# A change to a kernel

A Trainium2 kernel in raw Bass. Each change is traced through the code before it is run; then its result is given, and at the end why.

## The inputs

The reference program's inputs, by name, type and shape:

~~~text
L0_attn_x: float32 [8, 512, 256]
L0_attn_Wq: float32 [256, 2048]
L0_attn_bq: float32 [2048]
L0_attn_Wk: float32 [256, 512]
L0_attn_bk: float32 [512]
L0_attn_Wv: float32 [256, 512]
L0_attn_bv: float32 [512]
L0_attn_Wo: float32 [2048, 256]
L0_attn_bo: float32 [256]
L0_ffn_weight: float32 [256, 256]
L0_ffn_bias: float32 [256]
L0_ffn_ln_gamma: float32 [256]
L0_ffn_ln_beta: float32 [256]
~~~

## The kernel

This version passes the check below. Parts that the changes do not touch are left out, as marked.

~~~python
from contextlib import ExitStack
import numpy as np
import concourse.bass as bass
from concourse import mybir
F32 = mybir.dt.float32
F32R = mybir.dt.float32r
BF16 = mybir.dt.bfloat16
ALU = mybir.AluOpType
ACT = mybir.ActivationFunctionType
AX = mybir.AxisListType
P = 128
BATCHES, SEQ, E = 8, 512, 256
NQ, NKV, HD = 16, 4, 128
WINDOW = 64
ROPE_BASE = 10000.0
LN_EPS = 1e-5
Q_EPS = 1e-5
MASKED = -1e30
GROUP = NQ // NKV
CHUNK = WINDOW
BLOCKS = SEQ // P
EC = E // P
UNITS = NKV * BLOCKS
HALF = HD // 2
COLUMNS = (NQ, NKV, NKV, EC, EC)
TENSOR = """
    K1c Q4c
    S0c O13p W14p T15p
# ... lines 29 to 44 left out
VECTOR = """
# ... lines 46 to 60 left out
    max14c probsT12c V00n add_Q1i Q2n inv14c heads12c probsT13c Q3n
    max15c add_Q2i add_Q3i V01n inv15c
"""
SCALAR = """
    heads13p probsT14p K1c Q4c heads14p probsT15p w8f
    exp0c Q5c mask2c
    exp1c V10c probsT0c heads15p Q6c mask3c Q7c heads0c probsT1c
    exp2c K2c Q8c mask4c heads1c probsT2c YT0p
    exp3c Q9c mask5c heads2c w9f w0i V11c probsT3c
    exp4c mask6c
    exp5c YT1p heads3c mask7c probsT4c Q10c Q11c
    exp6c heads4c probsT5c mask8c K3c
    exp7c w1i heads5c probsT6c mask9c YT0n Q12c
    exp8c heads6c mask10c probsT7c YT1n Q13c w2i Q14c
    exp9c heads7c probsT8c mask11c Q15c
    exp10c heads8c probsT9c XT0n w3i w4i XT1n w5i w6i mask12c w7i
    exp11c heads9c probsT10c mask13c K0n Q0n
    exp12c heads10c probsT11c mask14c Q1n V00n
    exp13c heads11c mask15c probsT12c Q2n
    exp14c heads12c probsT13c Q3n mask0n V01n
    exp15c mask1n
"""
GPSIMD = """
    K1c Q4c
    probs0c Q5c scale0p norm0p
    probs1c Q6c Q7c
    probs2c K2c scale1p Q8c
    probs3c norm1p bias0p Q9c scale0n
    probs4c scale1n bias1p half0i
    probs5c norm0n Q10c Q11c
    probs6c K3c residual0c bias0n
    probs7c norm1n Q12c bias1n
    probs8c ascale0n anorm0n Q13c Q14c
    probs9c ascale1n anorm1n Q15c
    probs10c
    probs11c K0n
    probs12c Q0n
    probs13c Q1n Q2n
    probs14c Q3n
    probs15c
"""
SYNC = """
    load0c stage8i stage9f store0p store1p shift1c shift0n
"""
def steps(table):
    found = []
    for step in table.split():
        name = step[:-1].rstrip("0123456789")
        index = step[len(name):-1]
        found.append((name, (int(index[0]), int(index[1])) if name == "V" else int(index or 0), PART[step[-1]]))
    return found
PART = {"p": "prev", "c": "cur", "n": "next", "i": "prologue", "f": "first"}
JOB_KINDS = ("K", "Q", "V", "YT", "FO", "XT")
class Phase:
    def __init__(self, name, b):
        self.name, self.b, self.parts = name, b, PARTS[name]
    def has(self, part):
        return part in self.parts
    def steps(self, table):
        return [x for x in steps(table) if x[2] in (*self.parts, self.name)]
    def unit(self, x):
        return UNITS * (self.b + {"prev": -1, "cur": 0, "next": 1}[x[2]]) + x[1]
PARTS = {
# ... lines 124 to 129 left out
ORDER = list(PARTS)
MIDDLES = BATCHES - 2
ALL_JOBS = [x for x in steps(TENSOR) if x[0] in JOB_KINDS]
NORMS = [("norm2", 0, "prev"), ("norm2", 1, "prev"), ("norm1", 0, "next"), ("norm1", 1, "next"),
         ("norm_attn", 0, "next"), ("norm_attn", 1, "next")]
class Tally:
    def __init__(self, items, weight):
        self.items, self.weight = items, weight
    def in_pass(self, name):
        return sum(self.weight(x) for x in self.items if x[2] in PARTS[name])
    def start(self, phase):
        n = sum(self.in_pass(name) * (MIDDLES if name == "middle" else 1)
                for name in ORDER[:ORDER.index(phase.name)])
        return n + (phase.b - 1) * self.in_pass("middle") if phase.name == "middle" else n
    def before(self, phase, item):
        held = [x for x in self.items if x[2] in phase.parts]
        return self.start(phase) + sum(self.weight(x) for x in held[:held.index(item)])
    def after(self, phase, item):
        return self.before(phase, item) + self.weight(item)
    def parity(self, phase, item):
        assert self.in_pass("middle") % 2 == 0
        return self.before(Phase(phase.name, 1), item) % 2
def of(*kinds):
    return lambda x: int(x[0] in kinds)
BANKED = Tally(ALL_JOBS, lambda x: 1)
BY_KIND = {kind: Tally(ALL_JOBS, of(kind)) for kind in ("V", "YT", "FO", "XT")}
ROPED = Tally(ALL_JOBS, of("Q", "K"))
VALUES = BY_KIND["V"]
FFN_IN = BY_KIND["YT"]
FFN_OUT = BY_KIND["FO"]
XN = BY_KIND["XT"]
Y_HALVES = Tally(ALL_JOBS, of("YT", "XT"))
SHIFTS = Tally(ALL_JOBS, lambda x: int(x[0] == "V" and x[1][1] == 1))
BIASED = {part: Tally(ALL_JOBS, lambda x, part=part: int(x[0] == "YT" and x[2] == part)) for part in ("prev", "next")}
NORMED = Tally(NORMS, lambda x: 1)
def last_in_bank(phase, x):
    earlier = {"first": "prologue", "middle": "first", "last": "first", "epilogue": "last"}
    held = [y for y in ALL_JOBS if y[2] in phase.parts]
    if phase.name in earlier:
        held = [y for y in ALL_JOBS if y[2] in PARTS[earlier[phase.name]]] + held
    at = len(held) - 1 - held[::-1].index(x)
    if at < 2:
        return None, None
    was, between = held[at - 2], held[at - 1]
    tally = ROPED if was[0] in ("Q", "K") else BY_KIND[was[0]]
    return was, tally.before(phase, x) - tally.weight(between)
def block_kernel(nc, x, wq, wk, wv, wo, ffn_wT, columns, rows, rope_tables, mask, ident, out):
    x_t = x.rearrange("b (k p) e -> b p k e", p=P)
    out_t = out.rearrange("b (k p) e -> b p k e", p=P)
    with ExitStack() as ctx:
        def sb(name, shape, dt=F32):
            return ctx.enter_context(nc.sbuf_tensor(name, shape, dt))
        def psum(name, shape, dt=F32):
            return ctx.enter_context(nc.psum_tensor(name, shape, dt))
        def sem(name):
            return ctx.enter_context(nc.semaphore(name))
        wq_s = sb("wq_s", [P, 2, EC, NQ * HD], F32R)
        wk_s = sb("wk_s", [P, 2, EC, NKV * HD], F32R)
# ... lines 188 to 198 left out
        probs = sb("probs", [P, 2, 4, P])
        probsT = sb("probsT", [P, 2, 2, GROUP * CHUNK], F32R)
        headsT = sb("headsT", [P, 2, GROUP, 2, CHUNK], F32R)
        neg_max = sb("neg_max", [P, 2, 4])
        row_sum = sb("row_sum", [P, 2, 4])
        inv_sum = sb("inv_sum", [P, 2, 4])
        rope_cos = sb("rope_cos", [P, 2, SEQ])
        rope_sin = sb("rope_sin", [P, 2, SEQ])
        rope_t = sb("rope_t", [P, 2, SEQ])
        cos_t, sin_t = rope_t[:, 0, :], rope_t[:, 1, :]
        x_in = sb("x_in", [P, BLOCKS, E])
        x_mid = sb("x_mid", [P, BLOCKS, E])
        x_res = sb("x_res", [P, BLOCKS, E])
        y = sb("y", [P, 2, E])
# ... lines 213 to 216 left out
        columns_s = sb("columns_s", [P, sum(COLUMNS)])
        bq_s, bk_s, bv_s, gamma_s, beta_s = (columns_s[:, sum(COLUMNS[:i]):sum(COLUMNS[:i + 1])]
                                             for i in range(len(COLUMNS)))
        parts = sb("parts", [P, BLOCKS, 6])
        stats = sb("stats", [P, BLOCKS, 2])
        minus_mean = sb("minus_mean", [P, BLOCKS])
        tmp = sb("tmp", [P, BLOCKS])
        rstd = sb("rstd", [P, BLOCKS])
        minus_half = sb("minus_half", [P, BLOCKS])
        minus_one = sb("minus_one", [P, BLOCKS])
        thr = sb("thr", [P, 4])
        scores_p = [psum(f"scores_p{i}", [P, 4, P]) for i in range(2)]
        probsT_p = psum("probsT_p", [P, 4, P])
        heads_p = psum("heads_p", [P, GROUP, 2, CHUNK])
        job_p = [psum(f"job_p{i}", [P, SEQ]) for i in range(2)]
        attn_p = [psum(f"attn_p{i}", [P, 2, E]) for i in range(2)]
        consts_in = sem("consts_in")
        tern_in = sem("tern_in")
        rows_in = sem("rows_in")
# ... lines 236 to 239 left out
        split_lo = sem("split_lo")
        v_shifted = sem("v_shifted")
        abs_summed = sem("abs_summed")
        scale_ready = sem("scale_ready")
# ... lines 244 to 257 left out
        heads_ready = sem("heads_ready")
        heads_hi = sem("heads_hi")
        heads_lo = sem("heads_lo")
        projected = sem("projected")
        attn_read = sem("attn_read")
        job_ready = sem("job_ready")
        rope_swapped = sem("rope_swapped")
        rope_cosed = sem("rope_cosed")
        rope_sined = sem("rope_sined")
        rope_added = sem("rope_added")
        v_hi = sem("v_hi")
        v_lo = sem("v_lo")
        ln_hi = sem("ln_hi")
# ... lines 271 to 278 left out
        rstd_ready = sem("rstd_ready")
        y_ready = sem("y_ready")
        biased = {part: sem(f"biased_{part}") for part in ("prev", "next")}
        res_ready = sem("res_ready")
        def quarter(w, i):
            return w.rearrange("(c p) n -> p c n", p=P)[:, :, i * SEQ:(i + 1) * SEQ]
        def heads_of(i):
            return wo.rearrange("(h d) n -> d h n", d=HD)[:, i * GROUP:(i + 1) * GROUP, :]
        def part_of(t, i):
            return [t[:, s, :, i * SEQ:(i + 1) * SEQ] for s in range(2)]
        def wo_part(i):
            return [wo_s[:, s, i * GROUP:(i + 1) * GROUP, :] for s in range(2)]
        def as_heads(t):
            return t.rearrange("p c n -> p (c n)").rearrange("p (h n) -> p h n", h=GROUP)
        stage_r = x_res[:, :, :].rearrange("p k e -> p (k e)").rearrange("p (c n) -> p c n", c=2)
        stage_p = probs[:, :, :, :].rearrange("p a k n -> p a (k n)")
        stage_q = [staging_q[:, i, :].rearrange("p (c n) -> p c n", c=2) for i in range(4)]
        PIECES = [
            (rope_cos[:, :, :], 0, quarter(wk, 0), part_of(wk_s, 0)),
            (rope_sin[:, :, :], 1, quarter(wq, 0), part_of(wq_s, 0)),
            (stage_r, 2, quarter(wv, 0), part_of(wv_s, 0)),
            (stage_p, 3, quarter(wq, 1), part_of(wq_s, 1)),
            (as_heads(stage_q[0]), 4, heads_of(0), wo_part(0)),
            (stage_q[1], 5, quarter(wq, 2), part_of(wq_s, 2)),
            (as_heads(stage_q[2]), 6, heads_of(1), wo_part(1)),
            (stage_q[3], 7, quarter(wq, 3), part_of(wq_s, 3)),
# ... lines 305 to 307 left out
        NEEDS = {"K": lambda i: 0, "V": lambda i: 2, "Q": lambda i: (1, 3, 5, 7)[i // GROUP]}
        WO_PIECE = (4, 6, 8, 9)
        def staged_before(n):
            return [i for i in range(n) if PIECES[i][1] == PIECES[n][1]]
        def passes():
            yield Phase("prologue", -1)
            yield Phase("first", 0)
            for b in range(1, BATCHES - 1):
                yield Phase("middle", b)
            yield Phase("last", BATCHES - 1)
            yield Phase("epilogue", BATCHES)
        def bank_of(phase, x):
            return job_p[BANKED.parity(phase, x)]
        def roped(x):
            kind, i, _ = x
            return q_s[(i // GROUP) % 2][:, :, i % GROUP, :] if kind == "Q" else k_s[:, i % 2, :]
        def as_roped(x, ap):
            return ap.rearrange("p (c q) -> p c q", q=CHUNK) if x[0] == "Q" else ap
        def norm_of(x):
            if x[0].startswith("a"):
                return ("norm_attn", *x[1:]), x_mid
            return (("norm2", *x[1:]), x_res) if x[2] == "prev" else (("norm1", *x[1:]), x_in)
        def variance_terms(norm):
            return (1.0, LN_EPS) if norm[0] == "norm_attn" else (1.0 + LN_EPS, LN_EPS * LN_EPS)
        def y_read_before(phase, x):
            own = ("XT" if x[0] == "anorm" else "YT", *x[1:])
            held = [z for z in Y_HALVES.items if z[2] in phase.parts and z[0] in ("YT", "XT")]
            at = held.index(own)
            return BANKED.after(phase, held[at - 1]) if at else BANKED.start(phase)
        def v_part(i, s):
            half, m = i
            width = NKV * HD // 2
            return v_s[:, s, 2 * m:2 * m + 2, half * width:(half + 1) * width]
        def flat_heads(ap):
            return ap.rearrange("p h c q -> p (h c q)")
        def xn_part(m, s):
            return xnT[:, s, :, 2 * P * m:2 * P * (m + 1)]
        block = ctx.enter_context(nc.Block())
        @block.sync
        def _(sp):
            def load_x(b, m):
                sp.dma_start(x_in[:, 2 * m:2 * m + 2, :], x_t[b][:, 2 * m:2 * m + 2, :]).then_inc(x_loaded[m], 16)
            def stage(n):
                where, s, src, _ = PIECES[n]
                if staged_before(n):
                    sp.wait_ge(split_lo, staged_before(n)[-1] + 1)
                sp.dma_start(where, src).then_inc(staged[s], 16)
            def stage_piece(_, x):
                stage(x[1])
            def load_next(phase, _):
                if phase.has("next"):
                    sp.wait_ge(ffn_added, FFN_OUT.start(phase))
                    for m in range(2):
                        load_x(phase.b + 1, m)
            def store_half(phase, x):
                m = x[1]
                sp.wait_ge(ffn_added, FFN_OUT.after(phase, ("FO", m, "prev")))
                sp.dma_start(out_t[phase.b - 1][:, 2 * m:2 * m + 2, :], x_res[:, 2 * m:2 * m + 2, :]).then_inc(out_stored, 16)
            def shift_values(phase, x):
                half = x[1]
                sp.wait_ge(v_lo, VALUES.after(phase, ("V", (half, 1), "cur" if half else "next")))
                cols = slice(half * NKV * HD // 2, (half + 1) * NKV * HD // 2)
                for s in range(2):
                    sp.dma_start(v_odd[0:CHUNK, s, :, cols].bitcast(F32),
                                 v_s[CHUNK:P, s, 0:BLOCKS - 1, cols].bitcast(F32)).then_inc(v_shifted, 16)
                    sp.dma_start(v_odd[CHUNK:P, s, :, cols].bitcast(F32),
                                 v_s[0:CHUNK, s, 1:BLOCKS, cols].bitcast(F32)).then_inc(v_shifted, 16)
            load_x(0, 0)
            sp.dma_start(ln_full[:, :, :], ffn_wT.rearrange("(c p) n -> p c n", p=P)).then_inc(tern_in, 16)
            load_x(0, 1)
            for dst, src in ((identf[:, :], ident), (columns_s[:, :], columns), (rows_s[:, :, :], rows.partition_broadcast(P))):
                sp.dma_start(dst, src).then_inc(rows_in, 16)
            for n in range(3):
                stage(n)
            for dst, src in ((rope_t[:, :, :], rope_tables), (mask_s[:, :], mask)):
                sp.dma_start(dst, src).then_inc(consts_in, 16)
            for n in range(3, 8):
                stage(n)
            for phase in passes():
                for x in phase.steps(SYNC):
                    {"load": load_next, "stage": stage_piece, "shift": shift_values, "store": store_half}[x[0]](phase, x)
            sp.wait_ge(out_stored, 2 * 16 * BATCHES)
        @block.tensor
        def _(pe):
            def three(dst, a, b, first, last, clears):
                for i, (p, q) in enumerate(((0, 0), (0, 1), (1, 0))):
                    mm = nc.tensor.matmul(dst, a(p), b(q), start=first and clears and i == 0,
                                          stop=last and i == 2, skip_group_check=True)
                return mm
            def scores(phase, x):
                u, (g, t) = phase.unit(x), divmod(x[1], BLOCKS)
                if t == 0:
                    pe.wait_ge(rope_added, ROPED.after(phase, ("Q", GROUP * g + GROUP - 1, "cur")) if g
                               else ROPED.start(phase))
                pe.wait_ge(mask_ready, u + 1)
                dst = scores_p[x[1] % 2]
                for cc in range(2):
# ... lines 405 to 411 left out
            def project(phase, x):
                u, (g, t) = phase.unit(x), divmod(x[1], BLOCKS)
                pe.wait_ge(heads_lo, u + 1)
                if phase.name == "first" and t == 0:
                    pe.wait_ge(split_lo, WO_PIECE[g] + 1)
                if g == 0 and t in (0, 2) and phase.has("prev"):
                    pe.wait_ge(attn_read, 2 * phase.b - (t == 0))
                for h in range(GROUP):
                    mm = three(attn_p[t // 2][:, t % 2, :], lambda s: headsT[:, s, h, :, :],
                               lambda s: wo_s[:, s, GROUP * g + h, :],
                               g == 0 and h == 0, g == NKV - 1 and h == GROUP - 1, t % 2 == 0)
                mm.then_inc(projected, 1)
            def values(phase, x):
                u, (g, t) = phase.unit(x), divmod(x[1], BLOCKS)
                pe.wait_ge(probsT_lo, u + 1)
                if x[1] in (0, UNITS // 2):
                    pe.wait_ge(v_shifted, 64 * (SHIFTS.after(phase, ("V", (1, 1), "cur")) if x[1]
                                                else SHIFTS.start(phase)))
                for cc in range(2):
                    c = 2 * t + cc
                    src, at = (v_s, max(c - 1, 0) // 2) if c == 0 or c % 2 else (v_odd, c // 2 - 1)
                    mm = three(heads_p[:, :, cc, :], lambda s: src[:, s, at, g * HD:(g + 1) * HD],
                               lambda s: probsT[:, s, cc, :], True, True, cc == 0)
                mm.then_inc(heads_ready, 1)
            def transpose_probs(phase, x):
                u = phase.unit(x)
                pe.wait_ge(probs_ready, u + 1)
                for k in range(4):
                    mm = nc.tensor.transpose(probsT_p[:, k, :], probs[:, x[1] % 2, k, :], identf[:, :])
                mm.then_inc(probsT_ready, 1)
            def wait_for_bank(phase, x):
                was, n = last_in_bank(phase, x)
                if was is None:
                    return
                if was[0] in ("Q", "K"):
                    pe.wait_ge(rope_cosed, n)
                elif was[0] == "V":
                    pe.wait_ge(v_lo, n)
                elif was[0] == "YT":
                    pe.wait_ge(ln_scaled, 2 * n)
                elif was[0] == "FO":
                    pe.wait_ge(ffn_added, n)
                elif was[0] == "XT":
                    pe.wait_ge(xn_lo, n)
            def job(phase, x):
                kind, i, _ = x
                bank = bank_of(phase, x)
                wait_for_bank(phase, x)
                if kind in NEEDS and phase.name in ("prologue", "first"):
                    pe.wait_ge(split_lo, NEEDS[kind](i) + 1)
                if x == ("K", 0, "next"):
                    pe.wait_ge(xn_lo, XN.after(phase, ("XT", 1, "next")))
                if kind in ("Q", "K"):
                    w = wq_s if kind == "Q" else wk_s
# ... lines 466 to 505 left out
        def _(dve):
            def split_low(_, x):
                n = x[1]
                where, _, _, dst = PIECES[n]
                dve.wait_ge(split_hi, n + 1)
                nc.vector.tensor_tensor(dst[1], where, dst[0].bitcast(F32), ALU.subtract).then_inc(split_lo, 1)
            def max_of(phase, x):
                i = x[1] % 2
                dve.wait_ge(scores_ready, phase.unit(x) + 1)
                nc.vector.tensor_reduce(neg_max[:, i, :], scores_p[i][:, :, :], AX.X, ALU.max,
                                        negate=True).then_inc(max_ready, 1)
            def invert_sums(phase, x):
                i = x[1] % 2
                dve.wait_ge(exp_ready, phase.unit(x) + 1)
                nc.vector.reciprocal(inv_sum[:, i, :], row_sum[:, i, :]).then_inc(inv_ready, 1)
            def heads_low(phase, x):
                g = x[1] // BLOCKS
                dve.wait_ge(heads_hi, phase.unit(x) + 1)
                nc.vector.scalar_tensor_tensor(
                    out=flat_heads(headsT[:, 1]), in0=flat_heads(heads_p[:, :]), scalar=bv_s[:, g:g + 1],
                    in1=flat_heads(headsT[:, 0]).bitcast(F32), op0=ALU.add, op1=ALU.subtract).then_inc(heads_lo, 1)
            def probsT_low(phase, x):
                dve.wait_ge(probsT_hi, phase.unit(x) + 1)
                nc.vector.tensor_tensor(probsT[:, 1, :, :], probsT_p[:, :, :].rearrange("p (c a) n -> p c (a n)", c=2),
                                        probsT[:, 0, :, :].bitcast(F32), ALU.subtract).then_inc(probsT_lo, 1)
            def rope_add(phase, x):
                x = (x[0].removeprefix("add_"), x[1], "next")
                r = ROPED.parity(phase, x)
                dve.wait_ge(rope_sined, ROPED.after(phase, x))
                dve.wait_ge(rope_cosed, ROPED.after(phase, x))
                nc.vector.tensor_tensor(roped(x), as_roped(x, rope_cos[:, r, :]), as_roped(x, rope_sin[:, r, :]),
                                        ALU.add).then_inc(rope_added, 1)
            def ffn_in_low(phase, x):
                x = ("YT", *x[1:])
                dve.wait_ge(ln_hi, FFN_IN.after(phase, x))
                nc.vector.tensor_tensor(lnT[:, 1, :, :], ln_full[:, :, :], lnT[:, 0, :, :].bitcast(F32),
                                        ALU.subtract).then_inc(ln_lo, 1)
            def take(phase, x):
                kind, i, part = x
                bank = bank_of(phase, x)
                halves = "p (k n) -> p k n"
                dve.wait_ge(job_ready, BANKED.after(phase, x))
                if kind in ("Q", "K"):
                    dve.wait_ge(rope_swapped, ROPED.after(phase, x))
                    n = ROPED.before(phase, x)
                    if not (phase.name == "prologue" and n < 2):
                        dve.wait_ge(rope_added, n - 1)
                    r = ROPED.parity(phase, x)
                    if x == ("K", 0, "next") and phase.name == "prologue":
                        dve.wait_ge(consts_in, 16 * 2)
                    bias = (bq_s if kind == "Q" else bk_s)[:, i:i + 1]
                    nc.vector.scalar_tensor_tensor(
                        out=rope_cos[:, r, :], in0=bank[:, :], scalar=bias, in1=cos_t,
                        op0=ALU.add, op1=ALU.mult).then_inc(rope_cosed, 1)
                if kind == "V":
                    dve.wait_ge(v_hi, VALUES.after(phase, x))
                    nc.vector.tensor_tensor(v_part(i, 1), bank[:, :].rearrange(halves, k=2), v_part(i, 0).bitcast(F32),
                                            ALU.subtract).then_inc(v_lo, 1)
                if kind == "XT":
                    dve.wait_ge(xn_hi, XN.after(phase, x))
                    nc.vector.tensor_tensor(xn_part(i, 1), bank[:, :].rearrange(halves, k=2),
                                            xn_part(i, 0).bitcast(F32), ALU.subtract).then_inc(xn_lo, 1)
                if kind == "YT":
                    if phase.name == "prologue" and i == 0:
                        dve.wait_ge(rows_in, 16 * 3)
                        dve.wait_ge(tern_ready, 1)
                    else:
                        dve.wait_ge(ln_lo, FFN_IN.before(phase, x))
                    for e in range(EC):
                        nc.vector.tensor_scalar(ln_full[:, e, :], bank[:, e * 2 * P:(e + 1) * 2 * P],
                                                gamma_s[:, e:e + 1], beta_s[:, e:e + 1],
                                                ALU.mult, ALU.add).then_inc(ln_scaled, 1)
                if kind == "FO":
                    src, dst = (x_res, x_res) if part == "prev" else (x_in, x_mid)
                    dve.wait_ge(biased[part], BIASED[part].after(phase, ("YT", i, part)))
                    if part == "next" and phase.has("cur"):
                        dve.wait_ge(res_ready, phase.b + 1)
                    nc.vector.scalar_tensor_tensor(
                        out=dst[:, 2 * i:2 * i + 2, :], in0=bank[:, :].rearrange(halves, k=2), scalar=0.5,
                        in1=src[:, 2 * i:2 * i + 2, :], op0=ALU.mult, op1=ALU.add).then_inc(ffn_added, 1)
# ... lines 586 to 602 left out
            def after_attention(phase, x):
                m = x[1]
                dve.wait_ge(projected, UNITS * phase.b - (0 if m else BLOCKS // 2))
                if m == 0:
                    dve.wait_ge(res_ready, phase.b)
                nc.vector.tensor_tensor(x_res[:, 2 * m:2 * m + 2, :], attn_p[m][:, :, :],
                                        x_res[:, 2 * m:2 * m + 2, :], ALU.add).then_inc(attn_read, 1)
# ... lines 610 to 636 left out
        def _(act):
            def split_high(_, x):
                n = x[1]
                where, s, _, dst = PIECES[n]
                act.wait_ge(staged[s], 16 * (len(staged_before(n)) + 1))
                nc.scalar.activation(dst[0], where, ACT.Copy).then_inc(split_hi, 1)
            def exp_of(phase, x):
                i = x[1] % 2
                act.wait_ge(max_ready, phase.unit(x) + 1)
                if phase.name == "first" and x[1] == 0:
                    act.wait_ge(split_lo, 4)
                for k in range(4):
                    ins = nc.scalar.activation(probs[:, i, k, :], scores_p[i][:, k, :], ACT.Exp,
                                               bias=neg_max[:, i, k:k + 1], accum_out=row_sum[:, i, k:k + 1])
                ins.then_inc(exp_ready, 1)
            def mask_bank(phase, x):
                u = phase.unit(x)
                if phase.name == "prologue":
                    act.wait_ge(consts_in, 16 * 2)
                    act.wait_ge(banks_open, x[1] + 1)
                elif not (phase.name == "first" and x[2] == "cur" and x[1] < 2):
                    act.wait_ge(exp_ready, u - 1)
                off = 0 if x[1] % BLOCKS == 0 else 2 * P
                nc.scalar.activation(scores_p[x[1] % 2][:, :, :].rearrange("p k n -> p (k n)"),
                                     mask_s[:, off:off + 4 * P], ACT.Copy).then_inc(mask_ready, 1)
            def heads_high(phase, x):
                g = x[1] // BLOCKS
                act.wait_ge(heads_ready, phase.unit(x) + 1)
                nc.scalar.activation(flat_heads(headsT[:, 0]), flat_heads(heads_p[:, :]), ACT.Identity,
                                     bias=bv_s[:, g:g + 1]).then_inc(heads_hi, 1)
            def probsT_high(phase, x):
                act.wait_ge(probsT_ready, phase.unit(x) + 1)
                nc.scalar.activation(probsT[:, 0, :, :], probsT_p[:, :, :].rearrange("p (c a) n -> p c (a n)", c=2),
                                     ACT.Copy).then_inc(probsT_hi, 1)
            def take(phase, x):
                kind, i, part = x
                bank = bank_of(phase, x)
                halves = "p (k n) -> p k n"
                act.wait_ge(job_ready, BANKED.after(phase, x))
                if kind in ("Q", "K"):
                    r = ROPED.parity(phase, x)
                    bias = (bq_s if kind == "Q" else bk_s)[:, i:i + 1]
                    if x == ("K", 0, "next") and phase.name == "prologue":
                        act.wait_ge(consts_in, 16 * 2)
                        act.wait_ge(split_lo, 2)
                    n = ROPED.before(phase, x)
                    if not (phase.name == "prologue" and n < 2):
                        act.wait_ge(rope_added, n - 1)
                    nc.scalar.activation(rope_sin[0:HALF, r, :], bank[HALF:P, :], ACT.Identity, bias=bias[HALF:P, :])
                    nc.scalar.activation(rope_sin[HALF:P, r, :], bank[0:HALF, :], ACT.Identity,
                                         bias=bias[0:HALF, :]).then_inc(rope_swapped, 1)
                if kind == "V":
                    if i[0] == 1 and phase.has("prev"):
                        act.wait_ge(heads_ready, UNITS * phase.b)
                    if i[0] == 0 and phase.has("cur"):
                        act.wait_ge(heads_ready, UNITS * phase.b + UNITS // 2)
                    nc.scalar.activation(v_part(i, 0), bank[:, :].rearrange(halves, k=2), ACT.Copy).then_inc(v_hi, 1)
                if kind == "XT":
                    nc.scalar.activation(xn_part(i, 0), bank[:, :].rearrange(halves, k=2), ACT.Copy).then_inc(xn_hi, 1)
                if kind == "YT":
                    act.wait_ge(ln_scaled, 2 * FFN_IN.after(phase, x))
                    nc.scalar.activation(lnT[:, 0, :, :], ln_full[:, :, :], ACT.Copy).then_inc(ln_hi, 1)
            for phase in passes():
                for x in phase.steps(SCALAR):
                    {"exp": exp_of, "mask": mask_bank, "heads": heads_high, "probsT": probsT_high,
                     "w": split_high}.get(x[0], take)(phase, x)
        @block.gpsimd
        def _(pool):
            def scale_of(phase, x):
                norm, _ = norm_of(x)
                half = slice(2 * x[1], 2 * x[1] + 2)
                factor, added = variance_terms(norm)
                pool.wait_ge(stats_ready, NORMED.after(phase, norm))
                nc.gpsimd.tensor_tensor(minus_mean[:, half], stats[:, half, 0], minus_one[:, half],
                                        ALU.mult).then_inc(rstd_step, 1)
                nc.gpsimd.tensor_scalar(tmp[:, half], stats[:, half, 1], factor, added, ALU.mult,
                                        ALU.add).then_inc(rstd_step, 1)
                pool.wait_ge(rstd_step, 2 * NORMED.after(phase, norm))
                nc.gpsimd.tensor_tensor(rstd[:, half], tmp[:, half], minus_half[:, half], ALU.pow).then_inc(rstd_ready, 1)
            def normalize(phase, x):
                (norm, src), m = norm_of(x), x[1]
                pool.wait_ge(rstd_ready, NORMED.after(phase, norm))
                if phase.name == "prologue" and x == ("norm", 0, "next"):
                    pool.wait_ge(scale_ready, 1)
                else:
                    pool.wait_ge(job_ready, y_read_before(phase, x))
                for k in range(2):
                    at = 2 * m + k
                    ins = nc.gpsimd.tensor_scalar(y[:, k, :], src[:, at, :], minus_mean[:, at:at + 1],
                                                  rstd[:, at:at + 1], ALU.add, ALU.mult)
                ins.then_inc(y_ready, 1)
            def normalize_probs(phase, x):
                i = x[1] % 2
                pool.wait_ge(inv_ready, phase.unit(x) + 1)
                nc.gpsimd.tensor_tensor(probs[:, i, :, :], probs[:, i, :, :],
                                        inv_sum[:, i, :].unsqueeze(2).to_broadcast([P, 4, P]),
                                        ALU.mult).then_inc(probs_ready, 1)
            def rope(phase, x):
                r = ROPED.parity(phase, x)
                if phase.name == "prologue" and x[:2] == ("K", 0):
                    pool.wait_ge(consts_in, 16 * 2)
                pool.wait_ge(rope_swapped, ROPED.after(phase, x))
                nc.gpsimd.tensor_tensor(rope_sin[:, r, :], rope_sin[:, r, :], sin_t, ALU.mult).then_inc(rope_sined, 1)
                if phase.name == "prologue":
                    return
                pool.wait_ge(rope_sined, ROPED.after(phase, x))
                pool.wait_ge(rope_cosed, ROPED.after(phase, x))
                kind, i, part = x
                g = (i // GROUP if kind == "Q" else i) + (NKV if part == "next" else 0)
                if phase.has("cur") and not (phase.name == "first" and g == 1):
                    pool.wait_ge(scores_ready, UNITS * phase.b + BLOCKS * (g - 1))
                nc.gpsimd.tensor_tensor(roped(x), as_roped(x, rope_cos[:, r, :]), as_roped(x, rope_sin[:, r, :]),
                                        ALU.add).then_inc(rope_added, 1)
            def bias_residual(phase, x):
                _, m, part = x
                buf = x_res if part == "prev" else x_in
                pool.wait_ge(y_ready, Y_HALVES.after(phase, ("YT", m, part)))
                nc.gpsimd.tensor_tensor(buf[:, 2 * m:2 * m + 2, :], buf[:, 2 * m:2 * m + 2, :],
                                        half_b.unsqueeze(1).to_broadcast([P, 2, E]), ALU.add).then_inc(biased[part], 1)
            def halve_bias(_, x):
                pool.wait_ge(rows_in, 16 * 3)
                nc.gpsimd.tensor_scalar(half_b, half_b, 0.5, None, ALU.mult).then_inc(bias_ready, 1)
                pool.wait_ge(bias_ready, 1)
            def residual(phase, _):
                if phase.has("prev"):
                    pool.wait_ge(out_stored, 2 * 16 * phase.b)
                else:
                    pool.wait_ge(split_lo, len(PIECES))
                    pool.wait_ge(ffn_added, FFN_OUT.start(phase))
                nc.gpsimd.tensor_tensor(x_res[:, :, :], x_mid[:, :, :],
                                        bo_t.unsqueeze(1).to_broadcast([P, BLOCKS, E]), ALU.add).then_inc(res_ready, 1)
            nc.gpsimd.memset(minus_half[:, :], -0.5).then_inc(power_ready, 1)
            nc.gpsimd.memset(minus_one[:, :], -1.0).then_inc(power_ready, 1)
            pool.wait_ge(power_ready, 2)
            for phase in passes():
                for x in phase.steps(GPSIMD):
                    {"probs": normalize_probs, "scale": scale_of, "ascale": scale_of,
                     "norm": normalize, "anorm": normalize, "bias": bias_residual,
                     "residual": residual, "half": halve_bias}.get(x[0], rope)(phase, x)
def constants():
    half = np.arange(HALF, dtype=np.float32)
    freqs = np.float32(1.0) / np.float32(ROPE_BASE) ** (np.float32(2.0) * half / np.float32(HD))
    angles = (np.arange(SEQ, dtype=np.float32)[:, None] * freqs[None, :]).astype(np.float32).T.astype(np.float64)
    scale = float(HD) ** -0.25
    cosT = (np.concatenate([np.cos(angles)] * 2) * scale).astype(np.float32)
    sinT = (np.concatenate([-np.sin(angles), np.sin(angles)]) * scale).astype(np.float32)
    q = np.arange(P)[:, None] % CHUNK
    key = np.arange(P)[None, :]
    windowed = (key - CHUNK <= q) & (q - (key - CHUNK) <= WINDOW)
    causal = key <= q
    mask = np.concatenate([causal] * 2 + [windowed] * 4, axis=1)
    return cosT, sinT, np.where(mask, 0.0, MASKED), np.eye(P)
def kernel(L0_attn_x, L0_attn_Wq, L0_attn_bq, L0_attn_Wk, L0_attn_bk, L0_attn_Wv, L0_attn_bv, L0_attn_Wo,
# ... lines 790 to 793 left out
    def evens_first(w):
        w = np.asarray(w)
        heads = w.reshape(*w.shape[:-1], -1, HALF, 2)
        return np.ascontiguousarray(np.swapaxes(heads, -1, -2).reshape(w.shape))
    def by_head(b):
        return np.ascontiguousarray(np.asarray(b).reshape(-1, HD).T)
# ... lines 800 to 805 left out
        "columns": np.concatenate([by_head(evens_first(L0_attn_bq)), by_head(evens_first(L0_attn_bk)),
                                   by_head(L0_attn_bv), by_head(L0_ffn_ln_gamma), by_head(L0_ffn_ln_beta)], axis=1),
        "rows": np.stack([np.asarray(L0_ffn_bias), np.asarray(L0_attn_bo)]),
        "rope_tables": np.stack([cosT, sinT], axis=1), "mask": mask.astype(ml_dtypes.bfloat16),
        "ident": eye.astype(np.float32),
    }
    nc = bacc.Bacc("TRN2", target_bir_lowering=False, num_devices=1)
    args = [nc.dram_tensor(name, a.shape, mybir.dt.from_np(a.dtype), kind="ExternalInput").ap()
            for name, a in arrays.items()]
    out = nc.dram_tensor("out", (BATCHES, SEQ, E), F32, kind="ExternalOutput").ap()
    block_kernel(nc, *args, out)
    r = run_bass_kernel_spmd(nc, [arrays], core_ids=[0])
    return r.results[0]["out"]
~~~

## The check

Each version is built for the chip and then run in the instruction-level simulator with its race detector on. The run must end, and the outputs must be finite and agree with the reference within bounds. A version can fail by a data race, a semaphore race, a deadlock, NaN or inf, wrong values, a read of memory that it has not written, or a refusal by the build. The simulator fills memory that was never written with NaN and refuses most reads of bytes that still belong to an earlier tile.

## Change 1, to the kernel above

~~~diff
--- before.py
+++ after.py
@@ -19,6 +19,7 @@
 GROUP = NQ // NKV
 CHUNK = WINDOW
 BLOCKS = SEQ // P
+ROPES = 4
 EC = E // P
 UNITS = NKV * BLOCKS
 HALF = HD // 2
@@ -65,15 +66,15 @@
     heads13p probsT14p K1c Q4c heads14p probsT15p w8f
     exp0c Q5c mask2c
     exp1c V10c probsT0c heads15p Q6c mask3c Q7c heads0c probsT1c
-    exp2c K2c Q8c mask4c heads1c probsT2c YT0p
+    exp2c norm0p K2c Q8c mask4c heads1c probsT2c YT0p
     exp3c Q9c mask5c heads2c w9f w0i V11c probsT3c
-    exp4c mask6c
+    exp4c norm1p mask6c
     exp5c YT1p heads3c mask7c probsT4c Q10c Q11c
-    exp6c heads4c probsT5c mask8c K3c
+    exp6c norm0n heads4c probsT5c mask8c K3c
     exp7c w1i heads5c probsT6c mask9c YT0n Q12c
-    exp8c heads6c mask10c probsT7c YT1n Q13c w2i Q14c
-    exp9c heads7c probsT8c mask11c Q15c
-    exp10c heads8c probsT9c XT0n w3i w4i XT1n w5i w6i mask12c w7i
+    exp8c norm1n heads6c mask10c probsT7c YT1n Q13c w2i Q14c
+    exp9c heads7c probsT8c anorm0n mask11c Q15c
+    exp10c heads8c probsT9c XT0n anorm1n w3i w4i XT1n w5i w6i mask12c w7i
     exp11c heads9c probsT10c mask13c K0n Q0n
     exp12c heads10c probsT11c mask14c Q1n V00n
     exp13c heads11c mask15c probsT12c Q2n
@@ -81,26 +82,33 @@
     exp15c mask1n
 """
 GPSIMD = """
-    K1c Q4c
-    probs0c Q5c scale0p norm0p
-    probs1c Q6c Q7c
-    probs2c K2c scale1p Q8c
-    probs3c norm1p bias0p Q9c scale0n
-    probs4c scale1n bias1p half0i
-    probs5c norm0n Q10c Q11c
-    probs6c K3c residual0c bias0n
-    probs7c norm1n Q12c bias1n
-    probs8c ascale0n anorm0n Q13c Q14c
-    probs9c ascale1n anorm1n Q15c
-    probs10c
-    probs11c K0n
-    probs12c Q0n
-    probs13c Q1n Q2n
-    probs14c Q3n
+    K1c
+    probs0c scale0p Q4c Q5c
+    probs1c Q6c
+    probs2c scale1p Q7c K2c
+    probs3c bias0p Q8c scale0n
+    probs4c scale1n bias1p Q9c half0i
+    probs5c
+    probs6c residual0c Q10c Q11c bias0n
+    probs7c bias1n K3c
+    probs8c ascale0n Q12c Q13c
+    probs9c ascale1n Q14c
+    probs10c Q15c
+    probs11c
+    probs12c K0n Q0n
+    probs13c Q1n
+    probs14c Q2n Q3n
     probs15c
 """
 SYNC = """
-    load0c stage8i stage9f store0p store1p shift1c shift0n
+    load0c K1c Q4c
+    Q5c stage9f Q6c Q7c
+    K2c Q8c
+    Q9c shift1c
+    store0p Q10c Q11c store1p
+    K3c stage8i
+    Q12c Q13c Q14c Q15c
+    K0n Q0n Q1n Q2n Q3n shift0n
 """
 def steps(table):
     found = []
@@ -146,9 +154,8 @@
         return self.start(phase) + sum(self.weight(x) for x in held[:held.index(item)])
     def after(self, phase, item):
         return self.before(phase, item) + self.weight(item)
-    def parity(self, phase, item):
-        assert self.in_pass("middle") % 2 == 0
-        return self.before(Phase(phase.name, 1), item) % 2
+    def turn(self, phase, item, buffers):
+        return self.before(phase, item) % buffers
 def of(*kinds):
     return lambda x: int(x[0] in kinds)
 BANKED = Tally(ALL_JOBS, lambda x: 1)
@@ -202,8 +209,9 @@
         neg_max = sb("neg_max", [P, 2, 4])
         row_sum = sb("row_sum", [P, 2, 4])
         inv_sum = sb("inv_sum", [P, 2, 4])
-        rope_cos = sb("rope_cos", [P, 2, SEQ])
-        rope_sin = sb("rope_sin", [P, 2, SEQ])
+        rope_raw = sb("rope_raw", [P, 2, SEQ])
+        rope_cos = sb("rope_cos", [P, ROPES, SEQ])
+        rope_sin = sb("rope_sin", [P, ROPES, SEQ])
         rope_t = sb("rope_t", [P, 2, SEQ])
         cos_t, sin_t = rope_t[:, 0, :], rope_t[:, 1, :]
         x_in = sb("x_in", [P, BLOCKS, E])
@@ -220,6 +228,7 @@
         parts = sb("parts", [P, BLOCKS, 6])
         stats = sb("stats", [P, BLOCKS, 2])
         minus_mean = sb("minus_mean", [P, BLOCKS])
+        shift = sb("shift", [P, BLOCKS])
         tmp = sb("tmp", [P, BLOCKS])
         rstd = sb("rstd", [P, BLOCKS])
         minus_half = sb("minus_half", [P, BLOCKS])
@@ -261,6 +270,7 @@
         projected = sem("projected")
         attn_read = sem("attn_read")
         job_ready = sem("job_ready")
+        rope_taken = sem("rope_taken")
         rope_swapped = sem("rope_swapped")
         rope_cosed = sem("rope_cosed")
         rope_sined = sem("rope_sined")
@@ -294,8 +304,8 @@
         stage_p = probs[:, :, :, :].rearrange("p a k n -> p a (k n)")
         stage_q = [staging_q[:, i, :].rearrange("p (c n) -> p c n", c=2) for i in range(4)]
         PIECES = [
-            (rope_cos[:, :, :], 0, quarter(wk, 0), part_of(wk_s, 0)),
-            (rope_sin[:, :, :], 1, quarter(wq, 0), part_of(wq_s, 0)),
+            (rope_cos[:, 0:2, :], 0, quarter(wk, 0), part_of(wk_s, 0)),
+            (rope_sin[:, 0:2, :], 1, quarter(wq, 0), part_of(wq_s, 0)),
             (stage_r, 2, quarter(wv, 0), part_of(wv_s, 0)),
             (stage_p, 3, quarter(wq, 1), part_of(wq_s, 1)),
             (as_heads(stage_q[0]), 4, heads_of(0), wo_part(0)),
@@ -317,7 +327,7 @@
             yield Phase("last", BATCHES - 1)
             yield Phase("epilogue", BATCHES)
         def bank_of(phase, x):
-            return job_p[BANKED.parity(phase, x)]
+            return job_p[BANKED.turn(phase, x, 2)]
         def roped(x):
             kind, i, _ = x
             return q_s[(i // GROUP) % 2][:, :, i % GROUP, :] if kind == "Q" else k_s[:, i % 2, :]
@@ -372,6 +382,15 @@
                                  v_s[CHUNK:P, s, 0:BLOCKS - 1, cols].bitcast(F32)).then_inc(v_shifted, 16)
                     sp.dma_start(v_odd[CHUNK:P, s, :, cols].bitcast(F32),
                                  v_s[0:CHUNK, s, 1:BLOCKS, cols].bitcast(F32)).then_inc(v_shifted, 16)
+            def swap_halves(phase, x):
+                n = ROPED.before(phase, x)
+                sp.wait_ge(rope_taken, n + 1)
+                if n < 2:
+                    sp.wait_ge(split_lo, 2)
+                elif n >= ROPES:
+                    sp.wait_ge(rope_added, n + 1 - ROPES)
+                for to, at in ((slice(0, HALF), slice(HALF, P)), (slice(HALF, P), slice(0, HALF))):
+                    sp.dma_start(rope_sin[to, n % ROPES, :], rope_raw[at, n % 2, :]).then_inc(rope_swapped, 16)
             load_x(0, 0)
             sp.dma_start(ln_full[:, :, :], ffn_wT.rearrange("(c p) n -> p c n", p=P)).then_inc(tern_in, 16)
             load_x(0, 1)
@@ -385,7 +404,8 @@
                 stage(n)
             for phase in passes():
                 for x in phase.steps(SYNC):
-                    {"load": load_next, "stage": stage_piece, "shift": shift_values, "store": store_half}[x[0]](phase, x)
+                    {"load": load_next, "stage": stage_piece, "shift": shift_values, "store": store_half,
+                     "K": swap_halves, "Q": swap_halves}[x[0]](phase, x)
             sp.wait_ge(out_stored, 2 * 16 * BATCHES)
         @block.tensor
         def _(pe):
@@ -444,6 +464,7 @@
                 if was is None:
                     return
                 if was[0] in ("Q", "K"):
+                    pe.wait_ge(rope_taken, n)
                     pe.wait_ge(rope_cosed, n)
                 elif was[0] == "V":
                     pe.wait_ge(v_lo, n)
@@ -530,7 +551,7 @@
                                         probsT[:, 0, :, :].bitcast(F32), ALU.subtract).then_inc(probsT_lo, 1)
             def rope_add(phase, x):
                 x = (x[0].removeprefix("add_"), x[1], "next")
-                r = ROPED.parity(phase, x)
+                r = ROPED.turn(phase, x, ROPES)
                 dve.wait_ge(rope_sined, ROPED.after(phase, x))
                 dve.wait_ge(rope_cosed, ROPED.after(phase, x))
                 nc.vector.tensor_tensor(roped(x), as_roped(x, rope_cos[:, r, :]), as_roped(x, rope_sin[:, r, :]),
@@ -546,11 +567,10 @@
                 halves = "p (k n) -> p k n"
                 dve.wait_ge(job_ready, BANKED.after(phase, x))
                 if kind in ("Q", "K"):
-                    dve.wait_ge(rope_swapped, ROPED.after(phase, x))
                     n = ROPED.before(phase, x)
-                    if not (phase.name == "prologue" and n < 2):
-                        dve.wait_ge(rope_added, n - 1)
-                    r = ROPED.parity(phase, x)
+                    if n >= ROPES:
+                        dve.wait_ge(rope_added, n + 1 - ROPES)
+                    r = ROPED.turn(phase, x, ROPES)
                     if x == ("K", 0, "next") and phase.name == "prologue":
                         dve.wait_ge(consts_in, 16 * 2)
                     bias = (bq_s if kind == "Q" else bk_s)[:, i:i + 1]
@@ -668,23 +688,31 @@
                 act.wait_ge(probsT_ready, phase.unit(x) + 1)
                 nc.scalar.activation(probsT[:, 0, :, :], probsT_p[:, :, :].rearrange("p (c a) n -> p c (a n)", c=2),
                                      ACT.Copy).then_inc(probsT_hi, 1)
+            def normalize(phase, x):
+                (norm, src), m = norm_of(x), x[1]
+                act.wait_ge(rstd_ready, 2 * NORMED.after(phase, norm))
+                if phase.name == "prologue" and x == ("norm", 0, "next"):
+                    act.wait_ge(scale_ready, 1)
+                else:
+                    act.wait_ge(job_ready, y_read_before(phase, x))
+                for k in range(2):
+                    at = 2 * m + k
+                    ins = nc.scalar.activation(y[:, k, :], src[:, at, :], ACT.Identity, bias=shift[:, at:at + 1],
+                                               scale=rstd[:, at:at + 1])
+                ins.then_inc(y_ready, 1)
             def take(phase, x):
                 kind, i, part = x
                 bank = bank_of(phase, x)
                 halves = "p (k n) -> p k n"
                 act.wait_ge(job_ready, BANKED.after(phase, x))
                 if kind in ("Q", "K"):
-                    r = ROPED.parity(phase, x)
                     bias = (bq_s if kind == "Q" else bk_s)[:, i:i + 1]
                     if x == ("K", 0, "next") and phase.name == "prologue":
-                        act.wait_ge(consts_in, 16 * 2)
-                        act.wait_ge(split_lo, 2)
+                        act.wait_ge(rows_in, 16 * 3)
                     n = ROPED.before(phase, x)
-                    if not (phase.name == "prologue" and n < 2):
-                        act.wait_ge(rope_added, n - 1)
-                    nc.scalar.activation(rope_sin[0:HALF, r, :], bank[HALF:P, :], ACT.Identity, bias=bias[HALF:P, :])
-                    nc.scalar.activation(rope_sin[HALF:P, r, :], bank[0:HALF, :], ACT.Identity,
-                                         bias=bias[0:HALF, :]).then_inc(rope_swapped, 1)
+                    if n >= 2:
+                        act.wait_ge(rope_swapped, 32 * (n - 1))
+                    nc.scalar.activation(rope_raw[:, n % 2, :], bank[:, :], ACT.Identity, bias=bias).then_inc(rope_taken, 1)
                 if kind == "V":
                     if i[0] == 1 and phase.has("prev"):
                         act.wait_ge(heads_ready, UNITS * phase.b)
@@ -699,6 +727,7 @@
             for phase in passes():
                 for x in phase.steps(SCALAR):
                     {"exp": exp_of, "mask": mask_bank, "heads": heads_high, "probsT": probsT_high,
+                     "norm": normalize, "anorm": normalize,
                      "w": split_high}.get(x[0], take)(phase, x)
         @block.gpsimd
         def _(pool):
@@ -713,18 +742,8 @@
                                         ALU.add).then_inc(rstd_step, 1)
                 pool.wait_ge(rstd_step, 2 * NORMED.after(phase, norm))
                 nc.gpsimd.tensor_tensor(rstd[:, half], tmp[:, half], minus_half[:, half], ALU.pow).then_inc(rstd_ready, 1)
-            def normalize(phase, x):
-                (norm, src), m = norm_of(x), x[1]
-                pool.wait_ge(rstd_ready, NORMED.after(phase, norm))
-                if phase.name == "prologue" and x == ("norm", 0, "next"):
-                    pool.wait_ge(scale_ready, 1)
-                else:
-                    pool.wait_ge(job_ready, y_read_before(phase, x))
-                for k in range(2):
-                    at = 2 * m + k
-                    ins = nc.gpsimd.tensor_scalar(y[:, k, :], src[:, at, :], minus_mean[:, at:at + 1],
-                                                  rstd[:, at:at + 1], ALU.add, ALU.mult)
-                ins.then_inc(y_ready, 1)
+                pool.wait_ge(rstd_ready, 2 * NORMED.before(phase, norm) + 1)
+                nc.gpsimd.tensor_tensor(shift[:, half], minus_mean[:, half], rstd[:, half], ALU.mult).then_inc(rstd_ready, 1)
             def normalize_probs(phase, x):
                 i = x[1] % 2
                 pool.wait_ge(inv_ready, phase.unit(x) + 1)
@@ -732,10 +751,10 @@
                                         inv_sum[:, i, :].unsqueeze(2).to_broadcast([P, 4, P]),
                                         ALU.mult).then_inc(probs_ready, 1)
             def rope(phase, x):
-                r = ROPED.parity(phase, x)
+                r = ROPED.turn(phase, x, ROPES)
                 if phase.name == "prologue" and x[:2] == ("K", 0):
                     pool.wait_ge(consts_in, 16 * 2)
-                pool.wait_ge(rope_swapped, ROPED.after(phase, x))
+                pool.wait_ge(rope_swapped, 32 * ROPED.after(phase, x))
                 nc.gpsimd.tensor_tensor(rope_sin[:, r, :], rope_sin[:, r, :], sin_t, ALU.mult).then_inc(rope_sined, 1)
                 if phase.name == "prologue":
                     return
@@ -771,7 +790,7 @@
             for phase in passes():
                 for x in phase.steps(GPSIMD):
                     {"probs": normalize_probs, "scale": scale_of, "ascale": scale_of,
-                     "norm": normalize, "anorm": normalize, "bias": bias_residual,
+                     "bias": bias_residual,
                      "residual": residual, "half": halve_bias}.get(x[0], rope)(phase, x)
 def constants():
     half = np.arange(HALF, dtype=np.float32)
@@ -809,7 +828,7 @@
         "rope_tables": np.stack([cosT, sinT], axis=1), "mask": mask.astype(ml_dtypes.bfloat16),
         "ident": eye.astype(np.float32),
     }
-    nc = bacc.Bacc("TRN2", target_bir_lowering=False, num_devices=1)
+    nc = bacc.Bacc("TRN2", target_bir_lowering=False, num_devices=1, dynamic_dma_scratch_size=2048)
     args = [nc.dram_tensor(name, a.shape, mybir.dt.from_np(a.dtype), kind="ExternalInput").ap()
             for name, a in arrays.items()]
     out = nc.dram_tensor("out", (BATCHES, SEQ, E), F32, kind="ExternalOutput").ap()
~~~

### Trace

1. Hunks in order.
   - `ROPES = 4`.
   - SCALAR gains `norm*`/`anorm*` steps and GPSIMD loses them. GPSIMD ropes move later. SYNC gains `K*`/`Q*` steps.
   - `parity` becomes `turn(phase, item, buffers)`.
   - `rope_raw` is new with 2 slots, `rope_cos`/`rope_sin` go to 4 slots, `shift` is new, semaphore `rope_taken` is new.
   - PIECES 0 and 1 use slots `0:2`.
   - `swap_halves` on SP: two DMAs, each `rope_swapped` += 16.
   - PE waits also on `rope_taken`.
   - DVE drops the `rope_swapped` wait and uses `rope_added` n+1-ROPES.
   - ACT gains `normalize` and one copy into `rope_raw`.
   - Pool `scale_of` gains a `shift` product, with `rstd_ready` counting 2 per norm. `rope` waits `32 * ROPED.after`.
   - `dynamic_dma_scratch_size=2048`.

2. Space. Per partition, `rope_raw` is 2*512*4 = 4096 bytes, `rope_cos` and `rope_sin` add 4096 each, and `shift` adds 16: 12,304 bytes. The scratch argument goes to 2048; the Trainium skill puts the carveout at 16 KiB and ties it to descriptors written by GpSimd. No printed DMA is issued from gpsimd. The total cannot be formed from the printed lines, and the reduction exceeds the growth.

3. Operands. `nc.scalar.activation(y[:, k, :], src..., bias=shift[...], scale=rstd[...])` uses [P,1] pointers, which ACT takes. Value: rstd*x + (-mean*rstd), equal to the old (x-mean)*rstd. `shift` is written by Pool after its wait `2 * before + 1`, which covers rstd; ACT waits `2 * after`. The old cross-quadrant ACT copy is replaced by DMAs of 64 partitions by one row, where partitions come from dim 0. All legal.

4. `turn` against `parity`. For buffers 2, `before(phase, item) % 2` uses the real phase; the old assert said that the middle count is even, so the banks agree. The rope kinds count 20 per pass (K1..K3, Q4..Q15, then K0n, Q0n..Q3n), and 20 % 4 = 0. SP uses `n % ROPES`, the others `turn(..., ROPES)`: same slot.

5. Deadlock through program order. Per-pass rope indices: K1 0, Q4 1, Q5 2, Q6 3, Q7 4, K2 5, Q8 6, Q9 7, Q10 8, Q11 9, K3 10, Q12 11, Q13 12, Q14 13, Q15 14, K0n 15, Q0n 16 to Q3n 19. ACT, SP and Pool keep this order.
   - SP Q15 needs added 11 of the pass (K3, Pool row probs7); ACT takes Q15 in row exp9. That holds.
   - SP `store1p` sits after Q11, which needs K2 added in row probs2. `residual0c`, in row probs6, needs that store and precedes the Pool adds of Q10 and Q11; the store does not need those adds.
   - Pool K2 in row probs2 needs scores of unit 3, whose `mask3c` comes before Q7 on ACT.
   - `stage9f` precedes Q6c on SP, and `w9f` comes later on ACT. PIECES 8 and 9 are left out.
   
   No printed cycle appears.

6. Buffer reuse. Is `rope_sin` slot n%4 free? SP waits `rope_added` n+1-4, the add of swap n-4. For n<2 it waits `split_lo` 2, since pieces 0 and 1 stage in slots 0 and 1. `rope_cos` slot 0 in the prologue: the PE needs split weights before K0 (`NEEDS`), so DVE follows. Slots 2 and 3 are fresh. `rope_raw` reuse: ACT for n>=2 waits `rope_swapped` 32*(n-1), meant as "swaps 0..n-2 landed". Whether that count means so is the next question.

7. `rope_swapped` arithmetic in the prologue. ACT takes K0n (n=0) and Q0n (n=1), neither with a `rope_swapped` wait, since `if n >= 2`. So `rope_taken` reaches 2 with no swap landed. SP: swap 0 waits taken 1 and `split_lo` 2, then issues two DMAs. Swap 1 waits taken 2 and `split_lo` 2, then issues two more. SP waits on nothing between them that depends on swap 0 landing, so four DMAs, 64 counts in all, are in flight on one semaphore.

   Pool `rope` for K0n waits `rope_swapped` >= 32. Which increments can meet it? 16 from one half of swap 0 plus 16 from swap 1, or scattered engine counts. The Trainium skill's DMA page says that completion is not FIFO per issuing engine, and that two DMAs in flight sharing one semaphore can let such a wait pass before the earlier one has landed. So 32 does not identify swap 0.

8. Does another wait order them? In the steady state, swap n+1 needs `rope_taken` n+2. ACT take n+1 needs `rope_swapped` 32*n, swaps 0..n-1 only. SP's `rope_added` wait at n+1 is n-2, older still. Nothing there requires swap n. A middle trip: K1 and Q4 stand side by side on both ACT and SP. ACT Q5's wait `32*(n-1)` is itself met by mixed counts of swaps n-2 and n-1. It recurs every pass.

   The printed original semaphores differ. `staged[s]` is one per slot, `x_loaded[m]` one per half, and `consts_in`/`rows_in` are waited at their full totals. For `v_shifted`, V01n's shift follows heads12, whose PE work lies behind unit 8's wait for the earlier shift. Those counts are unambiguous; this one is not.

9. Consequence: an early Pool multiply would read a `rope_sin` half still being written, so a data hazard follows from the same cause. The wait itself is the first thing at fault.

10. `rstd`, `shift` and `minus_mean` now cross from Pool to ACT. Does Pool overwrite them before ACT reads?
    - `scale0n` follows probs3, hence exp3, which follows `norm0p` in row exp2. Closed.
    - `ascale0n` at probs8 follows `norm0n` in row exp6, and `ascale1n` at probs9 follows exp9, after `norm1n`. Closed.
    - `scale1n` follows probs4, hence exp4 only, and `norm1p` stands after `exp4c` on ACT. Pool's other wait is `stats_ready`, from statistics code and VECTOR rows that are left out. Unless those statistics come after `norm1p`, Pool writes `rstd[2:4]` and `shift[2:4]` while ACT reads them. The printed lines do not close it, nor prove it.

11. `y` reuse: ACT waits `job_ready` `y_read_before`, as Pool did. `bias_residual` waits `y_ready`, which now rises after ACT's read. Both hold.

12. Weighing. The `rope_swapped` wait is ambiguous from the first pair of ropes in the prologue, by printed lines alone. The `scale1n` overwrite is possible, comes later, and depends on unseen rows. The forecast is a semaphore race on `rope_swapped`, with a data race next in likelihood. The main doubt is whether the detector treats DMAs of one queue as ordered.

Verdict before the run: it fails with a semaphore race (chance of passing: 24 in 100).

### Result

The version failed with a data race.

~~~text
PsumBankConflict: PSUM bank conflict (core 0): DVE READ(job_p0) and the earlier Activation READ(job_p0) both use PSUM bank 4, partitions 0-31, and nothing orders them: the earlier instruction is Activation instruction #21 and engine DVE is only synchronized with Activation instructions through #20.
Prior Instruction I-9518 : ACT Activation wait:S[rows_in]>=48 out=[dt.float32@rope_raw_set:[[1024, 128], [1, 512]]] in=[dt.float32@job_p0_set:[[512, 128], [1, 512]], dt.float32@columns_s_set+16:[[28, 128], [1, 1]], 1, 0] func=ActivationFunctionType.Identity  update:S[rope_taken]++1
Current Instruction I-7184 : DVE TensorScalarPtr wait:S[consts_in]>=32 out=[dt.float32@rope_cos_set:[[2048, 128], [1, 512]]] in=[dt.float32@job_p0_set:[[512, 128], [1, 512]], dt.float32@columns_s_set+16:[[28, 128], [1, 1]], dt.float32@rope_t_set:[[1024, 128], [1, 512]]] op0=AluOpType.add reverse0=False op1=AluOpType.mult reverse1=False apply_transpose=False is_tensor_scalar_addr=False is_scalar_tensor_tensor=True is_tensor_tensor_scan=False negate_second_output=False  update:S[rope_cosed]++1
~~~

## Trying a fix

The message sets the DVE read of `job_p0` in I-7184 against the earlier read of that bank by Activation instruction #21, I-9518, in PSUM bank 4; DVE knows Activation only through #20. I-9518 is the copy into `rope_raw` that raises `rope_taken`; I-7184 is the cosine product. Both takes start from the same `job_ready` count. The deleted `dve.wait_ge(rope_swapped, ROPED.after(phase, x))` had put DVE second; nothing replaced it. DVE needs `rope_taken` at n + 1: this orders the bank reads without waiting for the DMAs. The same loss of order stands where step 7 found it: swap n + 1 can fill `rope_swapped` before swap n lands. Two semaphores by parity cure that, since swap n + 2 waits for an ACT take that waited for swap n.

~~~diff
--- before.py
+++ after.py
@@ -272,5 +272,5 @@
         job_ready = sem("job_ready")
         rope_taken = sem("rope_taken")
-        rope_swapped = sem("rope_swapped")
+        rope_swapped = [sem(f"rope_swapped{i}") for i in range(2)]
         rope_cosed = sem("rope_cosed")
         rope_sined = sem("rope_sined")
@@ -391,5 +391,5 @@
                     sp.wait_ge(rope_added, n + 1 - ROPES)
                 for to, at in ((slice(0, HALF), slice(HALF, P)), (slice(HALF, P), slice(0, HALF))):
-                    sp.dma_start(rope_sin[to, n % ROPES, :], rope_raw[at, n % 2, :]).then_inc(rope_swapped, 16)
+                    sp.dma_start(rope_sin[to, n % ROPES, :], rope_raw[at, n % 2, :]).then_inc(rope_swapped[n % 2], 16)
             load_x(0, 0)
             sp.dma_start(ln_full[:, :, :], ffn_wT.rearrange("(c p) n -> p c n", p=P)).then_inc(tern_in, 16)
@@ -569,4 +569,5 @@
                 if kind in ("Q", "K"):
                     n = ROPED.before(phase, x)
+                    dve.wait_ge(rope_taken, n + 1)
                     if n >= ROPES:
                         dve.wait_ge(rope_added, n + 1 - ROPES)
@@ -712,5 +713,5 @@
                     n = ROPED.before(phase, x)
                     if n >= 2:
-                        act.wait_ge(rope_swapped, 32 * (n - 1))
+                        act.wait_ge(rope_swapped[n % 2], 32 * (n // 2))
                     nc.scalar.activation(rope_raw[:, n % 2, :], bank[:, :], ACT.Identity, bias=bias).then_inc(rope_taken, 1)
                 if kind == "V":
@@ -755,5 +756,6 @@
                 if phase.name == "prologue" and x[:2] == ("K", 0):
                     pool.wait_ge(consts_in, 16 * 2)
-                pool.wait_ge(rope_swapped, 32 * ROPED.after(phase, x))
+                n = ROPED.before(phase, x)
+                pool.wait_ge(rope_swapped[n % 2], 32 * (n // 2 + 1))
                 nc.gpsimd.tensor_tensor(rope_sin[:, r, :], rope_sin[:, r, :], sin_t, ALU.mult).then_inc(rope_sined, 1)
                 if phase.name == "prologue":
~~~

DVE now reads a rope bank only after the ACT copy out of it. Each parity semaphore carries 32 counts per swap: ACT's `32 * (n // 2)` names swap n - 2, Pool's `32 * (n // 2 + 1)` names swap n. One more semaphore is used. A cycle is unlikely, because the deleted wait already implied the ACT take. The main doubt is `scale1n` against `norm1p` from step 10, which rests on left-out statistics rows, and the unseen space total. Chance of passing: 62 in 100.

The patched version deadlocked.

~~~text
DeadlockException: Deadlock detected!
simulate(): machine quiescent with 52 timeline(s) still parked — deadlock:
  core 0 I-10014: parked on SemWait { wait: SyncWait { sync_type: semaphore, id: 130, ant_name: Some("probsT_ready"), wait_mode: sem_ge_imm, wait_value: Some(18), wait_reg: None }, receive_overhead_ns: 8 }
  core 0 I-10016: parked on DeviceAcquire { device: Engine { engine: Activation, component: WAIT_STAGE }, role: OTHER, parts: DeviceParts { mask: 65535, mode: 0 } }
  core 0 I-10017: parked on DeviceAcquire { device: Engine { engine: Activation, component: WAIT_STAGE }, role: OTHER, parts: DeviceParts { mask: 65535, mode: 0 } }
  core 0 I-10018: parked on DeviceAcquire { device: Engine { engine: Activation, component: WAIT_STAGE }, role: OTHER, parts: DeviceParts { mask: 65535, mode: 0 } }
[cut]
~~~

### A second try, on top of the first

The bank conflict of the first try is gone; another fault now shows. ACT waits for `probsT_ready` 18, which is unit 17: `probsT1c` in batch 1, the first pass with prev steps. The message is cut before the other engines. Change 1 moved `norm0p` from Pool, ahead of `probs1c`, to ACT after `exp2c`, behind `probsT1c`. Likely, since the `TENSOR` rows are left out, PE places `YT0p` before that transpose and after the finished `heads0c` work, so each waits for the other. The norm must precede `probsT1c`; its inputs cannot need that step, since `scale0p` preceded `probs1c` before the change. `norm1p` has the same slip against `probsT3c`; placing it there also puts it before `exp4c`, closing the `scale1n` overwrite of step 10.

~~~diff
--- before.py
+++ after.py
@@ -66,8 +66,8 @@
     heads13p probsT14p K1c Q4c heads14p probsT15p w8f
     exp0c Q5c mask2c
-    exp1c V10c probsT0c heads15p Q6c mask3c Q7c heads0c probsT1c
-    exp2c norm0p K2c Q8c mask4c heads1c probsT2c YT0p
-    exp3c Q9c mask5c heads2c w9f w0i V11c probsT3c
-    exp4c norm1p mask6c
+    exp1c V10c probsT0c heads15p Q6c mask3c Q7c heads0c norm0p probsT1c
+    exp2c K2c Q8c mask4c heads1c probsT2c YT0p
+    exp3c Q9c mask5c heads2c w9f w0i V11c norm1p probsT3c
+    exp4c mask6c
     exp5c YT1p heads3c mask7c probsT4c Q10c Q11c
     exp6c norm0n heads4c probsT5c mask8c K3c
~~~

With `norm0p` before `probsT1c`, PE can pass `YT0p` and reach the transpose. Pool's `scale0p` and `scale1p` stand before `probs1c` and `probs3c`, so neither moved norm waits for the transpose behind it. Both orders keep the `y_ready` counts. The risk is the left-out rows: `YT1p` may stand before `V11c`, or the stores ahead of `Q10c` and `K3c` on SP may close another cycle. Passing is somewhat likelier than not. Chance of passing: 57 in 100.

The patched version passed the check.

The run confirms that the moved norms and the earlier edits pass together; the patched version was not run on a chip. The patch cures both reported faults and gives up where `norm0p` and `norm1p` stood on ACT and DVE's start before ACT's copy out of the bank, which was the first fault. The place of `YT0p` was a guess at left-out `TENSOR` rows. That `norm1p` had "the same slip" is not shown either: on Pool it stood after `probs3c`, not before it, and no run stopped at `probsT3c`. Moving `norm1p`, like the two `rope_swapped` semaphores, was tested by no run alone. PE's own `rope_taken` wait could go, since `rope_cosed` now implies it.

## Why change 1 failed

The rule that decides the first fault is stated by the message and by the Trainium skill's PSUM page: two engines may not access one bank and quadrant at once, two reads included. Before the change, DVE's wait for `rope_swapped`, which rose on ACT's second copy out of `bank`, protected these lines. On a chip the results can be wrong wherever the two reads overlap: that page measured ScalarE-read with VectorE-read raising `PSUM_COLLISION`, with mostly wrong data.

The rule behind the second fault: each engine waits in its own program order, so a step moved to another engine must stand before every wait there that depends on it through a third engine. On Pool `norm0p` stood before `probs1c`, and no wait for a transpose stood in front of it. That the link runs through `YT0p` on PE is likely, not shown: the `TENSOR` rows are left out.

The trace in hindsight. Step 1 listed "DVE drops the `rope_swapped` wait", but no later step visited it. Step 6 took up DVE only for `rope_cos` slots and the new ACT copy only for `rope_raw` slots, and step 3 judged operands without taking up that copy's read of `bank`. It was tacitly assumed that two reads of `bank` need no order. The other kinds in `take` do not rely on that: V and XT make DVE wait for `v_hi` and `xn_hi`, and in YT ACT waits for `ln_scaled` and reads `ln_full`, not `bank`.

Step 9's "first thing at fault" and step 12's ranking fell with this: the conflict is met at the first K0 take. The shared `rope_swapped` count of steps 7 and 8 follows from the DMA page, but no run reported it. The patched version does not have it.

Step 5 looked for cycles among the ropes, the stores and the staging, and did not take up the norms that had moved to ACT. Its "No printed cycle appears" left the deadlock open, since the rows that would show PE's side are left out.

Step 10 opened with a false item: `minus_mean` does not cross to ACT, whose `normalize` reads only `rstd` and `shift`; only Pool reads `minus_mean` now. Whether step 10's `scale1n` question was a real overwrite is not settled, since no run reported it. In the patched version `norm1p` comes before `exp4c`, which `scale1n` follows through `probs4c`, so it is closed.

To carry over. When a change removes a wait between two engines that read one PSUM bank, find what still orders the two reads, because on trn2 a ScalarE read and a VectorE read of one bank and quadrant collide when they overlap in time; and when it moves a step to another engine, check each wait that now stands in front of it.
